# A change to a kernel

A Trainium2 kernel in raw Bass. Each change is traced through the code before it is run; then its result is given, and at the end why.

## The inputs

From the reference program:

~~~python
kernel_name = 'mk_gnn_preln_d2_gnn_r8_2edf58'
~~~

The reference program's inputs, by name, type and shape:

~~~text
x: float32 [12500, 32]
src: int32 [400000]
dst: int32 [400000]
edge_attr_3: float32 [400000, 3]
edge_weight: float32 [400000]
L0_gnn_Wq: float32 [32, 32]
L0_gnn_Wk: float32 [32, 32]
L0_gnn_Wv: float32 [32, 32]
L0_gnn_Wo: float32 [32, 32]
L1_gnn_w1: float32 [1, 64]
L1_gnn_b1: float32 [64]
L1_gnn_w2: float32 [64, 384]
L1_gnn_b2: float32 [384]
~~~

## The kernel

This version passes the check below. Parts that the changes do not touch are left out, as marked.

~~~python
from contextlib import ExitStack
from math import pi, sqrt
import concourse.bass as bass
from concourse import mybir
FP32 = mybir.dt.float32
BF16 = mybir.dt.bfloat16
FP16 = mybir.dt.float16
I32 = mybir.dt.int32
U32 = mybir.dt.uint32
ALU = mybir.AluOpType
ACT = mybir.ActivationFunctionType
AX = mybir.AxisListType
P = 128
# ... lines 14 to 21 left out
T = 54
SLOTS = 3132
CHUNKS = SLOTS // T
PAIRS = CHUNKS // 2
# ... lines 26 to 28 left out
NINE = GROUPS * TRI
PACKS = 3
PACK = T // PACKS
# ... lines 32 to 38 left out
TURN = 2 * PACKS
SCANS = 4
SPC = T // NINE
SPP = SPC // PACKS
# ... lines 43 to 52 left out
HID = 64
VU = 8
JC = 16
COLS = 32
# ... lines 57 to 69 left out
def chain(engine, done, base=0):
# ... lines 71 to 73 left out
    def step(instruction, hold=True):
        count[0] += 1
        instruction.then_inc(done, 1)
        if hold:
            settle()
    step.count, step.settle = count, settle
    return step
def own_block(engine):
    engine.addr_align(alignment=256, offset=0, max_nops=0)
def pairs(engine, body):
    own_block(engine)
    with engine.Fori(0, PAIRS - 1) as i:
        body(i, False)
    body(PAIRS - 1, True)
def pairs_apart(engine, body):
    body(0, True, False)
    with engine.Fori(1, PAIRS - 1) as i:
        body(i, False, False)
    body(PAIRS - 1, False, True)
# ... lines 93 to 95 left out
def build_identity(pool, step, ident):
    step(pool.memset(ident[:, :], 0.0))
    step(pool.affine_select(out=ident[:, :], in_=ident[:, :], compare_op=ALU.not_equal, fill=1.0,
                            base=0, pattern=[[-1, P]], channel_multiplier=1))
def normalise(nc, vec, step, squares, x, h, mean, var, root_asked, root_done, asked):
    step(nc.vector.tensor_reduce(mean[:, :], x, axis=AX.X, op=ALU.add))
# ... lines 102 to 104 left out
    step(nc.vector.tensor_reduce(var[:, :], squares, axis=AX.X, op=ALU.add))
# ... lines 106 to 109 left out
    step(nc.vector.scalar_tensor_tensor(out=h, in0=h, scalar=0.0, in1=spread(var[:, :], D),
                                        op0=ALU.max, op1=ALU.mult))
def prologue(nc, a, k):
    with ExitStack() as ctx:
        sb = lambda name, shape, dt=FP32: ctx.enter_context(nc.sbuf_tensor(name, shape, dt))
        pb = lambda name, shape, dt=FP32: ctx.enter_context(nc.psum_tensor(name, shape, dt))
        sem = lambda name: ctx.enter_context(nc.semaphore(name))
# ... lines 117 to 147 left out
        ident = k["ident"]
        psT = pb("psT", [P, 2, 512])
        psM = pb("psM", [P, BATCH, 512])
        psC = pb("psC", [P, 512])
        x_loaded, w_loaded, samp_loaded = sem("x_loaded"), sem("w_loaded"), sem("samp_loaded")
        q_filled = sem("q_filled")
        pool_done, vec_done, act_done = sem("pool_done"), sem("vec_done"), sem("act_done")
        consts_ready, root_asked, root_done = sem("consts_ready"), sem("root_asked"), sem("root_done")
        staged, turned, hT_ready, projected, q_out, kv_out = (sem(n) for n in (
            "staged", "turned", "hT_ready", "projected", "q_out", "kv_out"))
        onehots, counted, rows_asked, ends_loaded = (sem(n) for n in ("onehots", "counted", "rows_asked", "ends_loaded"))
        rows_here = [sem(f"rows_here{i}") for i in range(PARTS)]
        first_asked, q_spread, tables, ptr_out, table_asked = (sem(n) for n in (
            "first_asked", "q_spread", "tables", "ptr_out", "table_asked"))
        own_here, qfirst_here, lns = sem("own_here"), sem("qfirst_here"), sem("lns")
        hT_free = sem("hT_free")
        with nc.Block(no_gpsimd_drain=True) as block:
# ... lines 165 to 189 left out
            def _(pool):
# ... lines 191 to 198 left out
                build_identity(nc.gpsimd, step, ident)
                pool.wait_ge(rows_asked, 1)
                for b in range(BB):
                    nc.gpsimd.indirect_dma_start(
                        drow[:, b, :], None, a["dst_rows"],
                        bass.IndirectOffsetOnAxis(ap=row_i[:, b:b + 1].bitcast(U32), axis=0),
# ... lines 205 to 207 left out
                for b in range(BLOCKS):
                    if b == BLOCKS - 10:
# ... lines 210 to 212 left out
                        mine_at = bass.IndirectOffsetOnAxis(ap=mine_i[:, :].bitcast(U32), axis=0)
# ... lines 214 to 217 left out
                    nc.gpsimd.indirect_dma_start(
                        a["qexp"], bass.IndirectOffsetOnAxis(ap=first_i[:, b:b + 1].bitcast(U32), axis=0),
# ... lines 220 to 223 left out
            def _(act):
# ... lines 225 to 231 left out
                with act.Fori(0, TURNS) as i:
                    act.wait_ge(turned, i + 1)
                    nc.scalar.activation(hT[:, :, :].rearrange("p g n -> p (g n)"),
                                         psT[:, :, :].rearrange("p a n -> p (a n)")[:, 0:BATCH * P],
                                         ACT.Copy).then_inc(hT_ready, 1)
                    act.wait_ge(projected, i + 1)
                    nc.scalar.activation(
                        q[:, bass.ds(i * (BATCH * GROUP), BATCH * GROUP), :].rearrange("p (g j) c -> p g j c", j=GROUP),
                        psM[:, :, 0:GROUP * 3 * D].rearrange("p g (j c) -> p g j c", j=GROUP)[:, :, :, 0:D],
                        ACT.Copy, scale=1.0 / sqrt(DH)).then_inc(q_out, 1)
            @block.tensor
            def _(pe):
# ... lines 244 to 250 left out
                with pe.Fori(0, TURNS) as i:
                    pe.wait_ge(staged, i + 1)
                    for g in range(BATCH):
                        last = nc.tensor.transpose(psT[:, (g * P) // 512, (g * P) % 512:(g * P) % 512 + P],
                                                   stage[:, g, :], ident[:, :])
# ... lines 256 to 262 left out
            def _(vec):
# ... lines 264 to 273 left out
                step(v.tensor_reduce(part[:, :], above[:, :, :], axis=AX.X, op=ALU.add))
# ... lines 275 to 296 left out
                for g in range(PARTS):
# ... lines 298 to 300 left out
                    step(v.tensor_reduce(ptr[:, at], below[:, :, :], axis=AX.X, op=ALU.add))
# ... lines 302 to 330 left out
def attention(nc, a, k):
    with ExitStack() as ctx:
        sb = lambda name, shape, dt=FP32: ctx.enter_context(nc.sbuf_tensor(name, shape, dt))
        sem = lambda name: ctx.enter_context(nc.semaphore(name))
# ... lines 335 to 356 left out
        frame = [sb(f"frame_out{b}", [P, T, 9]) for b in range(2)]
        sgn, inv, xy = sb("sgn", [P, T]), sb("inv", [P, T]), sb("xy", [P, T])
        zrow = sb("zrow", [2, STATE])
        w1, b1, scale = sb("w1", [P, 1]), sb("b1", [P, 1]), sb("scale", [P, 1])
        w_all, tops, scale0, ones_row = sb("w_all", [P, SLOTS]), sb("tops", [P, 3]), sb("scale0", [1, 1]), sb("ones_row", [1, P])
# ... lines 362 to 365 left out
        src_loaded, dst_loaded, attr_loaded, q_loaded, kv_here, stored = (
            [sem(f"{n}{b}") for b in range(2)] for n in ("src_loaded", "dst_loaded", "attr_loaded", "q_loaded", "kv_here", "stored"))
        kv_free, dst_free, attr_free, q_free = (sem(n) for n in ("kv_free", "dst_free", "attr_free", "q_free"))
        flags_ready, spread_ready, q_scanned, exps_asked, exps_ready = (sem(n) for n in (
            "flags_ready", "spread_ready", "q_scanned", "exps_asked", "exps_ready"))
        sums_ready, sums_copied, rn_asked, rn_ready = (sem(n) for n in ("sums_ready", "sums_copied", "rn_asked", "rn_ready"))
        frame_ready, frame_free = sem("frame_ready"), sem("frame_free")
        w_here, hid_stored = ([sem(f"{n}{q}") for q in range(2)] for n in ("w_here", "hid_stored"))
        w_loaded, scale_steps, scale_back = (sem(n) for n in ("w_loaded2", "scale_steps", "scale_back"))
        units_ready, high_ready, split_done = sem("units_ready"), sem("high_ready"), sem("split_done")
        frame_stored = [sem(f"frame_stored{b}") for b in range(2)]
        vec_done, zrow_set, chunk_begun = sem("vec_done2"), sem("zrow_set"), sem("chunk_begun")
        edges = lambda name: a[name].rearrange("(p s) -> p s", s=SLOTS)
        with nc.Block(no_gpsimd_drain=True) as block:
            @block.sync
            def _(sp):
# ... lines 382 to 385 left out
                def load_w(q, chunk):
                    for h in range(2):
                        sp.dma_start(w_row[q][h * HID:(h + 1) * HID, :],
                                     a["wT"][bass.ds(chunk * (T * P) + (2 * q + h) * PIECE, PIECE)].rearrange("(o n) -> o n", o=1).to_broadcast([HID, PIECE])
                                     ).then_inc(w_here[q], 16)
                def store_units(q, chunk):
                    for h in range(2):
                        frm, to = slice(h * HID, (h + 1) * HID), slice((2 * q + h) * PIECE, (2 * q + h + 1) * PIECE)
                        sp.dma_start(a["hid"][bass.ds(chunk * P, HID), to], high[q][frm, :]).then_inc(hid_stored[q], 16)
                        sp.dma_start(a["hid"][bass.ds(chunk * P + HID, HID), to], low[q][frm, :]).then_inc(hid_stored[q], 16)
# ... lines 396 to 398 left out
                for half in (slice(0, HID), slice(HID, P)):
# ... lines 400 to 403 left out
                def body(i, last):
                    for b in range(2):
# ... lines 406 to 416 left out
                        sp.dma_start(a["frame"].rearrange("(p s) c -> p (s c)", s=SLOTS)[:, bass.ds(at * 9, 9 * T)],
                                     frame[b][:, :, :].rearrange("p t c -> p (t c)")).then_inc(frame_stored[b], 16)
# ... lines 419 to 424 left out
                        sp.sem_inc(frame_free, 1)
                pairs(sp, body)
                for q in range(2):
                    sp.wait_ge(hid_stored[q], 64 * (CHUNKS + 1))
            @block.gpsimd
            def _(pool):
                own_block(pool)
                with pool.Fori(0, PAIRS) as i:
                    for b in range(2):
# ... lines 434 to 436 left out
                        for t in range(T):
                            nc.gpsimd.indirect_dma_start(
                                kv[b][:, t, :], None, a["kv"],
                                bass.IndirectOffsetOnAxis(ap=src_i[b][:, t:t + 1].bitcast(U32), axis=0)).then_inc(kv_here[b], 16)
            @block.tensor
            def _(pe):
                pe.wait_ge(scale_steps, 1)
                for j in range(3):
                    turn = nc.tensor.matmul(psD[0:1, j * P:(j + 1) * P], tops[:, j:j + 1], k["ident"][:, :], start=True, stop=True)
                turn.then_inc(scale_back, 1)
                pe.wait_ge(scale_steps, 2)
                nc.tensor.matmul(psD[:, 512:513], ones_row[:, :], scale0[:, :], start=True, stop=True).then_inc(scale_back, 1)
            @block.scalar
            def _(act):
# ... lines 451 to 455 left out
                def body(i, last):
                    for b in range(2):
# ... lines 458 to 460 left out
                        act.wait_ge(flags_ready, c1)
                        act.wait_ge(q_scanned, c1)
                        nc.scalar.activation(qrun, spread_front(same[:, :], D), ACT.Copy).then_inc(spread_ready, 1)
                        nc.scalar.activation(pen_c[:, :, :], spread_front(pen[:, :], HEADS), ACT.Copy).then_inc(spread_ready, 1)
                        act.wait_ge(q_loaded[b], i * 16 + 16)
                        nc.scalar.activation(qseed[:, :, 1:T1], qin[b][:, :, :].rearrange("p t c -> p c t"), ACT.Copy).then_inc(spread_ready, 1)
                        act.wait_ge(spread_ready, c1 * 3)
                        act.sem_inc(q_free, 1)
                        for q in range(2):
                            act.wait_ge(w_here[q], i * 64 + b * 32 + 32)
                            act.wait_ge(split_done, i * 4 + b * 2 + q + 1)
                            nc.scalar.activation(units, w_row[q][:, :], ACT.Relu, bias=b1[:, :], scale=w1[:, :]).then_inc(units_ready, 1)
                            act.wait_ge(units_ready, i * 4 + b * 2 + q + 1)
                            act.wait_ge(hid_stored[q], i * 128 + b * 64 + 64)
                            nc.scalar.activation(high[q][:, :], units, ACT.Copy).then_inc(high_ready, 1)
# ... lines 476 to 479 left out
                        nc.scalar.activation(decay_c.rearrange("p (h c) t -> p h c t", c=HC),
                                             decay[:, :, :].rearrange("p h (o t) -> p h o t", o=1).to_broadcast([P, HEADS, HC, T1]),
# ... lines 482 to 486 left out
                        nc.scalar.activation(out[b][:, :, 0:SUMS], sums[:, :, 1:T1].rearrange("p c t -> p t c"), ACT.Copy).then_inc(sums_copied, 1)
                        nc.scalar.activation(out[b][:, :, SUMS:STATE], peak[:, :, 1:T1].rearrange("p c t -> p t c"), ACT.Copy).then_inc(sums_copied, 1)
# ... lines 489 to 492 left out
                for b in range(2):
                    act.wait_ge(stored[b], 16 * (PAIRS + 1))
            @block.vector
            def _(vec):
# ... lines 497 to 505 left out
                for primed, n in ((kv_free, 2), (dst_free, 2), (attr_free, 2), (frame_free, 2), (q_scanned, 1), (sums_copied, 2),
                                  (split_done, 1), (hid_stored[0], 64), (hid_stored[1], 64)):
                    vec.sem_inc(primed, n)
                step(v.memset(ones_row[:, :], 1.0))
                vec.wait_ge(w_loaded, 80)
                for j, x in enumerate((w_all, w1, b1)):
                    step(v.tensor_reduce(tops[:, j:j + 1], x[:, :], axis=AX.X, op=ALU.max, apply_absolute_value=True))
                vec.sem_inc(scale_steps, 1)
                vec.wait_ge(scale_back, 1)
                at0 = lambda n: k["tops0"][:, n:n + 1]
                step(v.tensor_reduce(k["tops0"][:, 0:3], psD[0:1, 0:3 * P].rearrange("p (j n) -> p j n", j=3), axis=AX.X, op=ALU.max))
                step(v.tensor_tensor(at0(0), at0(0), at0(1), ALU.mult))
                step(v.tensor_tensor(at0(0), at0(0), at0(2), ALU.add))
                power_of_two(v, step, at0(0))
                step(v.reciprocal(at0(5), at0(0)))
                step(v.tensor_scalar(scale0[:, :], at0(5), TOP, None, ALU.mult))
                vec.sem_inc(scale_steps, 1)
                vec.wait_ge(scale_back, 2)
                step(v.tensor_copy(scale[:, :], psD[:, 512:513]))
                step(v.tensor_scalar(w1[:, :], w1[:, :], scale[:, :], None, ALU.mult))
                step(v.tensor_scalar(b1[:, :], b1[:, :], scale[:, :], None, ALU.mult))
# ... lines 527 to 530 left out
                with vec.Fori(0, PAIRS) as i:
                    step = chain(vec, vec_done, base + i * (2 * steps))
                    for b in range(2):
# ... lines 534 to 537 left out
                        step(v.tensor_reduce(rn[:, :], sq[:, :, :], axis=AX.X, op=ALU.add))
# ... lines 539 to 543 left out
                        vec.sem_inc(flags_ready, 1)
# ... lines 545 to 547 left out
                        vec.wait_ge(frame_free, c1)
                        fr = frame[b]
# ... lines 550 to 579 left out
                        step(v.tensor_reduce(score[:, :, 1:T1], qk[:, :, :, :], axis=AX.X, op=ALU.add))
# ... lines 581 to 589 left out
                        step(v.tensor_tensor(ev[:, :, 0:DH, 1:T1], kv[b][:, :, D:2 * D].rearrange("p t (h d) -> p h d t", d=DH),
                                             weight.rearrange("p h (o t) -> p h o t", o=1).to_broadcast([P, HEADS, DH, T]), ALU.mult))
# ... lines 592 to 596 left out
                vec.wait_ge(sums_copied, CHUNKS * 2 + 2)
def node_attention(nc, a, k):
    with ExitStack() as ctx:
        sb = lambda name, shape, dt=FP32: ctx.enter_context(nc.sbuf_tensor(name, shape, dt))
        pb = lambda name, shape, dt=FP32: ctx.enter_context(nc.psum_tensor(name, shape, dt))
        sem = lambda name: ctx.enter_context(nc.semaphore(name))
# ... lines 603 to 619 left out
        ident = k["ident"]
        psA, psB = pb("psA", [P, 3, P]), pb("psB", [P, 2, SUMS])
        psT = pb("psT3", [P, 2, 512])
        psM = pb("psM3", [P, 2, 512])
        wo_loaded, tail_ready, turned, rows_ready, ex_asked, ex_done, carry_ready, carry_back = (sem(n) for n in (
            "wo_loaded", "tail_ready", "turned3", "rows_ready", "ex_asked", "ex_done", "carry_ready", "carry_back"))
        patch_here, patch_ready, patched = sem("patch_here"), sem("patch_ready"), sem("patched")
        states_here = [sem(f"states_here{i}") for i in range(TURNS)]
        staged, stage_turned, hT_ready, projected, root_asked, root_done, h_ready, h_stored = (sem(n) for n in (
            "staged3", "stage_turned3", "hT_ready3", "projected3", "root_asked3", "root_done3", "h_ready3", "h_stored"))
        vec_done, pool_done = sem("vec_done3"), sem("pool_done3")
        with nc.Block(no_gpsimd_drain=True) as block:
# ... lines 632 to 643 left out
            def _(pool):
                step = chain(pool, pool_done)
                step(nc.gpsimd.memset(wo[:, :, :], 0.0))
                nc.gpsimd.indirect_dma_start(patch[:, :], None, a["state"], bass.IndirectOffsetOnAxis(
                    ap=k["end_i"][:, :].bitcast(U32), axis=0)).then_inc(patch_here, 16)
                pool.wait_ge(patch_ready, 1)
                nc.gpsimd.indirect_dma_start(a["state"], bass.IndirectOffsetOnAxis(
                    ap=k["patch_i"][:, :].bitcast(U32), axis=0), patch[:, :], None,
                    bounds_check=EDGES_PAD - 1, oob_is_err=False).then_inc(patched, 16)
                pool.wait_ge(patched, 16)
                for b in range(BLOCKS):
                    nc.gpsimd.indirect_dma_start(state[:, b, :], None, a["state"], bass.IndirectOffsetOnAxis(
                        ap=k["last_i"][:, b:b + 1].bitcast(U32), axis=0)).then_inc(states_here[b // per_turn], 16)
            @block.scalar
            def _(act):
# ... lines 659 to 663 left out
                for i in range(TURNS):
                    act.wait_ge(stage_turned, i + 1)
                    nc.scalar.activation(hT[:, :, :].rearrange("p g n -> p (g n)"),
                                         psT[:, :, :].rearrange("p a n -> p (a n)")[:, 0:BATCH * P],
                                         ACT.Copy).then_inc(hT_ready, 1)
# ... lines 669 to 671 left out
            def _(pe):
                pe.wait_ge(tail_ready, 1)
                for n in range(3):
                    last = nc.tensor.transpose(psA[0:SUMS, n, :], tail[:, n, :], ident[:, :])
                last.then_inc(turned, 1)
                pe.wait_ge(carry_ready, 1)
                nc.tensor.transpose(psB[:, 0, :], peaks[:, 0:P], ident[0:SUMS, 0:SUMS])
                nc.tensor.transpose(psB[:, 1, :], totals[:, 0:P], ident[0:SUMS, 0:SUMS]).then_inc(carry_back, 1)
                pe.wait_ge(wo_loaded, 16 * GROUP)
                for i in range(TURNS):
                    pe.wait_ge(staged, i + 1)
                    for g in range(BATCH):
                        last = nc.tensor.transpose(psT[:, g // 4, (g % 4) * P:(g % 4 + 1) * P], stage[:, g, :], ident[:, :])
# ... lines 685 to 691 left out
            def _(vec):
# ... lines 693 to 696 left out
                step(v.tensor_copy(tail[:, 2, :], k["whole"][:, :].to_broadcast([P, SUMS])))
# ... lines 698 to 728 left out
                for i in range(TURNS):
# ... lines 730 to 735 left out
                    step(v.tensor_tensor(
                        stage[:, :, :].rearrange("p g (j c) -> p (g j) c", j=GROUP)[:, 0:nb, :].rearrange("p b (h c) -> p b h c", c=DH),
                        st[:, :, :, 0:DH],
                        rden[:, 0:nb, :].rearrange("p b (h o) -> p b h o", o=1).to_broadcast([P, nb, HEADS, DH]), ALU.mult))
# ... lines 740 to 745 left out
                    step(v.tensor_copy(turned_hs[:, at, 0:VU], hs[:, at, 0:VU]))
                    step(v.tensor_copy(turned_hs[:, at, VU:D].rearrange("p b (i u) -> p b u i", i=3),
                                       hs[:, at, VU:D].rearrange("p b (u i) -> p b u i", i=3)))
                    vec.sem_inc(h_ready, 1)
def tensor_product(nc, a, k):
    with ExitStack() as ctx:
        sb = lambda name, shape, dt=FP32: ctx.enter_context(nc.sbuf_tensor(name, shape, dt))
        pb = lambda name, shape, dt=FP32: ctx.enter_context(nc.psum_tensor(name, shape, dt))
        sem = lambda name: ctx.enter_context(nc.semaphore(name))
        P1 = PACK + 1
        GC = NINE * COLS
        stack = sb("stack", [P, 2, 2 * HALF], FP16)
        capped = sb("capped", [P, 2, 2 * HALF], FP16)
        whigh, wlow = sb("whigh", [P, 384], FP16), sb("wlow", [P, 384], FP16)
        tops, tops0, scales0, scales = sb("tops4", [P, 1]), k["tops0"], sb("scales0", [1, 4]), sb("scales", [P, 4])
        ones_row = sb("ones_row4", [1, P])
        src_i = [sb(f"src4_{b}", [P, T], I32) for b in range(2)]
        feat = [sb(f"feat{h}", [P, PACK, D]) for h in range(PACKS)]
        frame = [sb(f"frame{b}", [P, T, 9]) for b in range(2)]
        ops = [sb(f"ops{b}", [P, PACK, 3 * JC]) for b in range(2)]
        parts, back = sb("parts", [P, PACK, 3, 3 * VU]), sb("back", [P, PACK, 3, 3 * VU])
        prod = [sb(f"prod{r}", [P, NINE, JC, COLS]) for r in range(2)]
        red = [sb(f"red{b}", [P, PACK, COLS]) for b in range(2)]
        seed, run = sb("seed", [P, D, P1]), k["run"]
        out = sb("out4", [P, PACK, D])
        raw, new = sb("raw4", [P, 2, 384]), sb("new4", [P, 2, 384])
# ... lines 772 to 779 stand in the diff
        feat_here = [sem(f"feat_here{h}") for h in range(PACKS)]
        feat_free, frame_free, stored = sem("feat_free"), sem("frame_free4"), sem("stored4")
        radial_ready, prod_done, prod_ready, sum_ready, sum_free = (sem(n) for n in (
            "radial_ready", "prod_done", "prod_ready", "sum_ready", "sum_free"))
# ... lines 784 to 789 stand in the diff
                sources = a["src"].rearrange("(p s) -> p s", s=SLOTS)
                frames = a["frame"].rearrange("(p s) c -> p (s c)", s=SLOTS)
                def load_src(b, at):
                    sp.dma_start(src_i[b][:, :], sources[:, bass.ds(at, T)]).then_inc(src_loaded[b], 16)
                def load_frame(b, at):
                    sp.dma_start(frame[b][:, :, :].rearrange("p t c -> p (t c)"), frames[:, bass.ds(at * 9, 9 * T)]).then_inc(frame_here[b], 16)
                def stack_up(r, pack, chunk, h, first=False):
                    if not first:
                        sp.wait_ge(radial_ready, (pack - 1) * GPP)
                    cols = slice(h * 2 * HALF, (h + 1) * 2 * HALF)
                    sp.dma_start(stack[:, r, :], a["hid"][bass.ds(chunk * P, P), cols]).then_inc(stacked[r], 16)
                    sp.dma_start(capped[0:HID, r, :], a["hid"][bass.ds(chunk * P, HID), cols]).then_inc(stacked[r], 16)
                load_src(0, 0)
                load_src(1, T)
                for half in (slice(0, HID), slice(HID, P)):
                    sp.dma_start(raw[half, 0, :], a["w2"]).then_inc(w_loaded, 16)
                sp.dma_start(raw[0:HID, 1, :], a["w2"]).then_inc(w_loaded, 16)
                sp.dma_start(raw[HID:P, 1, :], a["b2"].to_broadcast([HID, 384])).then_inc(w_loaded, 16)
                load_frame(0, 0)
                load_frame(1, T)
                for h in range(PACKS):
                    stack_up(h % 2, h, 0, h, h < 2)
                def body(i, last):
                    for b in range(2):
                        c1 = i * 2 + b + 1
                        if not (last and b == 1):
                            for h in range(PACKS):
                                pack = (b + 1) * PACKS + h
                                stack_up(pack % 2, i * (2 * PACKS) + pack, i * 2 + (b + 1), h)
                        if not last:
                            sp.wait_ge(frame_free, c1)
# ... lines 821 to 823 left out
            def _(pool):
                own_block(pool)
                with pool.Fori(0, PAIRS) as i:
                    for b in range(2):
                        pool.wait_ge(src_loaded[b], i * 16 + 16)
                        for h in range(PACKS):
                            pool.wait_ge(feat_free, i * TURN + b * PACKS + h + 1)
                            pool.sem_inc(pack_begun, 1)
                            for t in range(PACK):
                                nc.gpsimd.indirect_dma_start(
                                    feat[h][:, t, :], None, a["h2"],
                                    bass.IndirectOffsetOnAxis(ap=src_i[b][:, h * PACK + t:h * PACK + t + 1].bitcast(U32), axis=0)).then_inc(feat_here[h], 16)
            @block.tensor
            def _(pe):
                def radial(i, g):
                    pack, slot = g // GPP, g // GPP % 2
                    if g % GPP == 0:
                        pe.wait_ge(stacked[slot], (i + pack // 2) * 32 + 32)
                    pe.wait_ge(prod_done, 3 * (i * (2 * GPP) + g) + 3)
                    for t in range(TRI):
                        at = ((g % GPP) * TRI + t) * P
                        nc.tensor.matmul(psR[:, g % 2, t, 0:384], stack[:, slot, at:at + P], whigh[:, :], start=True, stop=False)
                        last_mm = nc.tensor.matmul(psR[:, g % 2, t, 0:384], capped[:, slot, at:at + P], wlow[:, :], start=False, stop=True)
# ... lines 847 to 854 stand in the diff
                        nc.tensor.matmul(into, ident[:, :], prod[r][:, :, j, :], start=(n == 0), stop=False)
                    pe.wait_ge(prod_ready, q + 1)
                    for j in range(FOLDS[s]):
# ... lines 858 to 866 stand in the diff
                def body(i, last):
                    for s in range(2 * SPP):
                        ahead = (2, GPP) if s % SPP == 0 else (GPP, GPP + 2)
                        for g in range(s // SPP * GPP + ahead[0], s // SPP * GPP + ahead[1]):
                            if not last or g < 2 * GPP:
                                radial(i, g)
                        sums(i, s)
                for i in range(TWO_PACKS):
                    body(i, i == TWO_PACKS - 1)
            @block.scalar
            def _(act):
# ... lines 878 to 883 stand in the diff
                    nc.scalar.activation(ops[j % 2][:, :, 0:VU], feat[j % PACKS][:, :, 0:VU], ACT.Copy).then_inc(ops_copied, 1)
                def turned(i, j):
                    act.wait_ge(turned_ready, i * TURN + j + 1)
                    o = ops[j % 2]
                    nc.scalar.activation(o[:, :, JC:JC + VU], o[:, :, 2 * JC + VU:3 * JC], ACT.Copy, scale=-1.0).then_inc(turned_copied, 1)
                    nc.scalar.activation(o[:, :, 2 * JC:2 * JC + VU], o[:, :, JC + VU:2 * JC], ACT.Copy).then_inc(turned_copied, 1)
                def evict(i, j, s):
                    if s == 0:
# ... lines 892 to 898 stand in the diff
                    nc.scalar.activation(seed[:, 0:VU, 1:P1], red[j % 2][:, :, 0:VU].rearrange("p t u -> p u t"), ACT.Copy).then_inc(seeded, 1)
                    at = j % PACKS * PACK + 1
                    nc.scalar.activation(same_c[:, :, 1:P1], spread_front(
                        k["same"][:, bass.ds(i * 2 + j // PACKS, 1), at:at + PACK].rearrange("p c t -> p (c t)"), VU), ACT.Copy).then_inc(flags_ready, 1)
                def store(i, j):
                    act.wait_ge(scanned, i * (TURN * SCANS) + j * SCANS + SCANS + 1)
                    act.wait_ge(stored, i * (TURN * 16) + j * 16 + 16)
                    nc.scalar.activation(out[:, :, :], run[:, :, 1:P1].rearrange("p c t -> p t c"), ACT.Copy).then_inc(run_copied, 1)
                    act.wait_ge(run_copied, i * TURN + j + 2)
# ... lines 908 to 924 stand in the diff
                            b = j // PACKS
                            act.dma_start(src_i[b][:, :], sources[:, bass.ds(i * (2 * T) + (b + 2) * T, T)]).then_inc(src_loaded[b], 16)
# ... lines 927 to 934 stand in the diff
                act.wait_ge(stored, 16 * (CHUNKS * PACKS + 1))
            @block.vector
            def _(vec):
                v = nc.vector
                for primed, n in ((feat_free, PACKS), (prod_done, 6), (sum_free, 2), (ops_free, 2),
                                  (red_free, 2), (scanned, 1), (run_copied, 1)):
                    vec.sem_inc(primed, n)
                step = chain(vec, vec_done)
                step(v.memset(zrow[:, :], 0.0))
                vec.sem_inc(zrow_set, 1)
                step(v.memset(capped[HID:P, :, :], TOP))
                step(v.memset(ones_row[:, :], 1.0))
                step(v.memset(run[:, :, PACK:P1], 0.0))
                step(v.memset(same_c[:, :, :], 0.0))
                vec.sem_inc(rows_set, 1)
                vec.wait_ge(w_loaded, 64)
                for x in range(2):
                    block_of = lambda lo, n: raw[:, x, lo:lo + n].rearrange("p (u v) -> p u v", u=VU)
                    r11 = raw[:, x, 192:384].rearrange("p (u v f) -> p u v f", u=VU, f=3)
                    to = new[:, x, 0:256].rearrange("p (j u) -> p u j", j=JC)
                    to_xy = new[:, x, 256:384].rearrange("p (j u) -> p u j", j=JC)
                    along, across = to[:, VU:2 * VU, VU:JC], to_xy[:, :, VU:JC]
                    for out_, frm, coef in (
                            (to[:, 0:VU, 0:VU], block_of(0, 64), N0 * C0),
                            (to[:, 0:VU, VU:JC], block_of(64, 64), N0 * C1 / sqrt(3.0)),
                            (to[:, VU:2 * VU, 0:VU], block_of(128, 64), N1 * C1 / sqrt(3.0)),
                            (to_xy[:, :, 0:VU], r11[:, :, :, 1], N1 * C1 / sqrt(6.0)),
                            (along, r11[:, :, :, 2], N1 * C2 * 2.0 / 3.0),
                            (across, r11[:, :, :, 2], -N1 * C2 / 3.0)):
                        step(v.tensor_scalar(out_, frm, coef, None, ALU.mult), hold=False)
                    step.settle()
                    for out_ in (along, across):
                        step(v.scalar_tensor_tensor(out=out_, in0=r11[:, :, :, 0], scalar=N1 * C0 / sqrt(3.0), in1=out_, op0=ALU.mult, op1=ALU.add))
                step(v.tensor_reduce(tops[:, :], new[:, 1, :], axis=AX.X, op=ALU.max, apply_absolute_value=True))
# ... lines 969 to 976 stand in the diff
                step(v.reciprocal(at0(6), at0(3)))
                step(v.tensor_scalar(scales0[:, 1:2], at0(6), TOP, None, ALU.mult))
                step(v.tensor_tensor(scales0[:, 2:3], at0(0), at0(3), ALU.mult))
                step(v.tensor_scalar(scales0[:, 2:3], scales0[:, 2:3], 1.0 / (TOP * TOP), None, ALU.mult))
# ... lines 981 to 987 stand in the diff
                bias, piece = new[HID:P, 1, :], new[HID:P, 0, :]
                step(v.tensor_scalar(bias, bias, scales[HID:P, 3:4], None, ALU.mult))
                step(v.memset(piece, 0.0))
                for j in range(3):
                    step(v.tensor_copy(wlow[HID:P, :], bias))
                    step(v.scalar_tensor_tensor(out=piece, in0=wlow[HID:P, :], scalar=ident[HID:P, HID + j:HID + j + 1], in1=piece, op0=ALU.mult, op1=ALU.add))
# ... lines 994 to 1008 stand in the diff
                    vec.sem_inc(feat_free, 1)
                    add_up = lambda n: v.tensor_reduce(ops[j % 2][:, :, n * JC + VU:(n + 1) * JC], parts[:, :, n, :].rearrange("p t (i u) -> p t u i", i=3),
                                                       axis=AX.X, op=ALU.add)
# ... lines 1012 to 1020 stand in the diff
                    if not (first and j == 0):
                        vec.wait_ge(sum_ready, q - 1)
                    if s == 0:
                        vec.wait_ge(turned_ready, i * TURN + j + 1)
                    for third in range(GROUPS):
                        g = GROUPS * s + third
                        ts = slice(g * TRI, (g + 1) * TRI)
                        vec.wait_ge(radial_ready, i * (TURN * GPP) + j * GPP + g + 1)
                        to = prod[r][:, third * TRI:(third + 1) * TRI, :, :]
                        for lo, n, frm in ((0, 2 * VU, 0), (2 * VU, VU, 256), (3 * VU, VU, 256)):
                            x = max(0, lo // VU - 1)
                            if s == 0 and third == 0 and x == 1:
                                vec.wait_ge(turned_copied, i * (TURN * 2) + j * 2 + 2)
                            v.tensor_tensor(to[:, :, :, lo:lo + n], psR[:, g % 2, :, frm:frm + n * JC].rearrange("p t (j u) -> p t j u", j=JC),
                                            ops[j % 2][:, ts, x * JC:(x + 1) * JC].rearrange("p t (j o) -> p t j o", o=1).to_broadcast([P, TRI, JC, n]),
                                            ALU.mult).then_inc(prod_done, 1)
                def fold(i, j, s):
                    q = i * (TURN * SPP) + j * SPP + s
# ... lines 1039 to 1055 stand in the diff
                    step(v.tensor_tensor(seed[:, VU:D, 1:P1], turn(0), turn(1), ALU.add))
                    step(v.tensor_tensor(seed[:, VU:D, 1:P1], seed[:, VU:D, 1:P1], turn(2), ALU.add), hold=False)
                def scan(step, i, j):
# ... lines 1059 to 1069 stand in the diff
                    step = chain(vec, vec_done, base + i * (TURN * per_pack) - (0 if first else of_finish))
                    for j in range(TURN):
                        begun, more = not (first and j == 0), not (last and j == TURN - 1)
                        products(i, j, 0, first)
                        fold(i, j, 0)
# ... lines 1075 to 1081 stand in the diff
                            rotate(step, i, j + 1)
                            operands(step, i, j + 1)
# ... lines 1084 to 1090 stand in the diff
def node_sums(nc, a, k):
    with ExitStack() as ctx:
        sb = lambda name, shape, dt=FP32: ctx.enter_context(nc.sbuf_tensor(name, shape, dt))
        pb = lambda name, shape, dt=FP32: ctx.enter_context(nc.psum_tensor(name, shape, dt))
        sem = lambda name: ctx.enter_context(nc.semaphore(name))
        per_turn = BATCH * GROUP
        blocks_of = lambda i: min(per_turn, BLOCKS - i * per_turn)
        tail, rows = sb("tail5", [P, 2, D]), sb("rows5", [D, 2, P])
        totals = sb("totals5", [D, P + 1])
        patch = sb("patch5", [P, D])
        state = sb("state5", [P, BLOCKS, D])
        psA, psB = pb("psA5", [P, 2, P]), pb("psB5", [P, D])
        tail_ready, turned, carry_ready, carry_back, patch_here, patch_ready, patched, x_ready, x_stored, vec_done = (
            sem(n) for n in ("tail_ready5", "turned5", "carry_ready5", "carry_back5", "patch_here5", "patch_ready5",
                             "patched5", "x_ready", "x_stored", "vec_done5"))
        sums_here = [sem(f"sums_here{i}") for i in range(TURNS)]
        with nc.Block(no_gpsimd_drain=True) as block:
# ... lines 1108 to 1116 left out
            def _(pool):
                nc.gpsimd.indirect_dma_start(patch[:, :], None, a["state2"], bass.IndirectOffsetOnAxis(
                    ap=k["end_i"][:, :].bitcast(U32), axis=0)).then_inc(patch_here, 16)
                pool.wait_ge(patch_ready, 1)
                nc.gpsimd.indirect_dma_start(a["state2"], bass.IndirectOffsetOnAxis(
                    ap=k["patch_i"][:, :].bitcast(U32), axis=0), patch[:, :], None,
                    bounds_check=EDGES_PAD - 1, oob_is_err=False).then_inc(patched, 16)
                pool.wait_ge(patched, 16)
                for b in range(BLOCKS):
                    nc.gpsimd.indirect_dma_start(state[:, b, :], None, a["state2"], bass.IndirectOffsetOnAxis(
                        ap=k["last_i"][:, b:b + 1].bitcast(U32), axis=0)).then_inc(sums_here[b // per_turn], 16)
            @block.tensor
            def _(pe):
                pe.wait_ge(tail_ready, 1)
                nc.tensor.transpose(psA[0:D, 0, :], tail[:, 0, :], k["ident"][:, :])
                nc.tensor.transpose(psA[0:D, 1, :], tail[:, 1, :], k["ident"][:, :]).then_inc(turned, 1)
                pe.wait_ge(carry_ready, 1)
                nc.tensor.transpose(psB[:, :], totals[:, 0:P], k["ident"][0:D, 0:D]).then_inc(carry_back, 1)
            @block.vector
            def _(vec):
                v = nc.vector
                step = chain(vec, vec_done)
                step(v.tensor_copy(tail[:, 0, :], k["run"][:, :, PACK]))
                step(v.tensor_copy(tail[:, 1, :], k["whole"][:, :].to_broadcast([P, D])))
# ... lines 1141 to 1150 left out
                for i in range(TURNS):
# ... lines 1152 to 1154 left out
                    step(v.tensor_tensor(k["res"][:, at, 0:VU], k["res"][:, at, 0:VU], state[:, at, 0:VU], ALU.add))
                    step(v.tensor_tensor(k["res"][:, at, VU:D].rearrange("p b (u o) -> p b u o", o=3),
                                         k["res"][:, at, VU:D].rearrange("p b (u o) -> p b u o", o=3),
                                         state[:, at, VU:D].rearrange("p b (o u) -> p b u o", o=3), ALU.add))
                    vec.sem_inc(x_ready, 1)
def gnn_kernel(nc, a):
    with ExitStack() as ctx:
        sb = lambda name, shape, dt=FP32: ctx.enter_context(nc.sbuf_tensor(name, shape, dt))
        k = {
            "ident": sb("ident", [P, P]),
# ... lines 1165 to 1172 left out
        k["same"] = sb("same_all", [P, CHUNKS, T + 1])
# ... lines 1174 to 1179 left out
        k["run"] = sb("run", [P, D, PACK + 1])
        tensor_product(nc, a, k)
        node_sums(nc, a, k)
def kernel(x, src, dst, edge_attr_3, edge_weight, L0_gnn_Wq, L0_gnn_Wk, L0_gnn_Wv, L0_gnn_Wo,
# ... lines 1184 to 1193 left out
    arrays = {
# ... lines 1195 to 1203 left out
        "w1": np.asarray(L1_gnn_w1).reshape(HID, 1), "b1": np.asarray(L1_gnn_b1).reshape(HID, 1),
# ... lines 1205 to 1208 left out
    for name, shape in (("kv", (NODES_PAD, 2 * D)), ("q", (NODES_PAD, D)), ("qexp", (EDGES_PAD, D)), ("ptr", (NODES_PAD, 2)),
                        ("state", (EDGES_PAD + 2, STATE)), ("h2", (NODES_PAD, D)), ("frame", (EDGES_PAD, 9)), ("state2", (EDGES_PAD + 1, D))):
        a[name] = nc.dram_tensor(f"scratch_{name}", shape, FP32, kind="Internal").ap()
    a["hid"] = nc.dram_tensor("scratch_hid", (CHUNKS * P, T * P), FP16, kind="Internal").ap()
# ... lines 1213 to 1216 left out
~~~

## The check

Each version is built for the chip and then run in the instruction-level simulator with its race detector on. The run must end, and the outputs must be finite and agree with the reference within bounds. A version can fail by a data race, a semaphore race, a deadlock, NaN or inf, wrong values, a read of memory that it has not written, or a refusal by the build. The simulator fills memory that was never written with NaN and refuses most reads of bytes that still belong to an earlier tile. The race detector takes semaphore waits and drains, with what follows from them, as order. Queue order serves between TensorE's matmuls and transposes, except in the row-tile case below; on another engine it does not order a compute instruction's write after an earlier compute instruction's read, whatever the distance. It also counts as data races, when nothing orders them, two engines on one PSUM bank and 32-partition quadrant, reads included; two matmuls from different row tiles of one tiling mode into one bank and quadrant; and two Pool instructions in which different Q7 cores both read or both write the same 16 partitions, the cores being counted from each operand's start partition. A wait on an engine's compute instruction covers its earlier compute instructions. Most reads of SBUF or PSUM bytes last written under another tensor's name are refused, padding included.

## Change 1, to the kernel above

~~~diff
--- before.py
+++ after.py
@@ -772,8 +772,10 @@
         zrow = sb("zrow4", [1, D])
         ident = k["ident"]
         psR = pb("psR", [P, 2, TRI, 512])
-        psS = pb("psS", [P, SPP, 512])
-        same_c = sb("same_c4", [P, VU, P1])
+        psS = pb("psS", [P, 512])
+        psF = pb("psF", [P, 512])
+        same_c = psF[:, 0:VU * P1].rearrange("p (c t) -> p c t", t=P1)
+        turn_frame = [psF[:, VU * P1 + n * 9 * PACK:VU * P1 + (n + 1) * 9 * PACK].rearrange("p (t c) -> p t c", c=9) for n in range(2)]
         w_loaded, zrow_set, rows_set = sem("w_loaded4"), sem("zrow_set4"), sem("rows_set")
         scales_steps, scales_back = sem("scales_steps"), sem("scales_back")
         src_loaded, frame_here, stacked = ([sem(f"{n}{b}") for b in range(2)] for n in ("src_loaded4", "frame_here", "stacked"))
@@ -784,6 +786,7 @@
         ops_copied, turned_ready, turned_copied, ops_free, flags_ready, red_free, scanned, run_copied = (sem(n) for n in (
             "ops_copied", "turned_ready", "turned_copied", "ops_free", "flags_ready4", "red_free", "scanned", "run_copied"))
         seeded, vec_done, pack_begun = sem("seeded"), sem("vec_done4"), sem("pack_begun")
+        frames_ready = sem("frames_ready4")
         with nc.Block(no_gpsimd_drain=True) as block:
             @block.sync
             def _(sp):
@@ -847,8 +850,8 @@
                     last_mm.then_inc(radial_ready, 1)
                 def sums(i, s):
                     r, q = s % 2, i * (2 * SPP) + s
-                    into = psS[:, s % SPP, 0:GC].rearrange("p (t c) -> p t c", c=COLS)
-                    pe.wait_ge(sum_free, q + 1)
+                    into = psS[:, 0:GC].rearrange("p (t c) -> p t c", c=COLS)
+                    pe.wait_ge(sum_free, q + 2)
                     pe.wait_ge(prod_done, q * (3 * GROUPS) + 3 * GROUPS + 6)
                     order = [j for j in range(FOLDS[s], JC) if not JC // 2 <= j < JC // 2 + FOLDS[s]]
                     for n, j in enumerate(order):
@@ -858,9 +861,9 @@
                         last_mm = nc.tensor.matmul(into, ident[:, :], prod[r][:, :, j, :], start=False, stop=(j == FOLDS[s] - 1))
                     last_mm.then_inc(sum_ready, 1)
                 pe.wait_ge(scales_steps, 1)
-                nc.tensor.matmul(psS[0:1, 0, 0:P], tops[:, :], ident[:, :], start=True, stop=True).then_inc(scales_back, 1)
+                nc.tensor.matmul(psS[0:1, 0:P], tops[:, :], ident[:, :], start=True, stop=True).then_inc(scales_back, 1)
                 pe.wait_ge(scales_steps, 2)
-                nc.tensor.matmul(psS[:, 0, 0:3], ones_row[:, :], scales0[:, 1:4], start=True, stop=True).then_inc(scales_back, 1)
+                nc.tensor.matmul(psS[:, 0:3], ones_row[:, :], scales0[:, 1:4], start=True, stop=True).then_inc(scales_back, 1)
                 pe.wait_ge(scales_steps, 3)
                 radial(0, 0)
                 radial(0, 1)
@@ -878,6 +881,16 @@
                 act.wait_ge(zrow_set, 1)
                 act.dma_start(a["state2"][EDGES_PAD:EDGES_PAD + 1, :], zrow[:, :]).then_inc(stored, 16)
                 sources = a["src"].rearrange("(p s) -> p s", s=SLOTS)
+                def frames(i, j, begun, more):
+                    for n, at, wanted in ((0, j - 1, begun), (1, j + 1, more)):
+                        if wanted:
+                            if n == 1 and at % PACKS == 0:
+                                act.wait_ge(frame_here[at // PACKS % 2], i * 16 + at // TURN * 16 + 16)
+                            slots = at % PACKS * PACK
+                            nc.scalar.activation(turn_frame[n], frame[at // PACKS % 2][:, slots:slots + PACK, :], ACT.Copy).then_inc(frames_ready, 1)
+                    if more and begun and (j - 1) % PACKS == PACKS - 1:
+                        act.wait_ge(frames_ready, i * (2 * TURN) + 2 * j + 1)
+                        act.sem_inc(frame_free, 1)
                 def scalars(i, j):
                     act.wait_ge(feat_here[j % PACKS], i * (2 * 16 * PACK) + (j // PACKS + 1) * (16 * PACK))
                     act.wait_ge(ops_free, i * TURN + j + 1)
@@ -892,7 +905,7 @@
                         act.wait_ge(red_free, i * TURN + j + 1)
                     act.wait_ge(sum_ready, i * (TURN * SPP) + j * SPP + s + 1)
                     nc.scalar.activation(red[j % 2][:, s * NINE:(s + 1) * NINE, :].rearrange("p t c -> p (t c)"),
-                                         psS[:, s, 0:GC], ACT.Copy, scale=scales[:, 2:3]).then_inc(sum_free, 1)
+                                         psS[:, 0:GC], ACT.Copy, scale=scales[:, 2:3]).then_inc(sum_free, 1)
                 def seeds(i, j):
                     act.wait_ge(sum_free, i * (TURN * SPP) + j * SPP + SPP + 2)
                     act.wait_ge(scanned, i * (TURN * SCANS) + j * SCANS + 1)
@@ -908,17 +921,20 @@
                     act.dma_start(a["state2"][0:EDGES_PAD, :].rearrange("(p s) c -> p (s c)", s=SLOTS)[:, bass.ds(i * (TURN * PACK * D) + j * (PACK * D), PACK * D)],
                                   out[:, :, :].rearrange("p t c -> p (t c)")).then_inc(stored, 16)
                 act.wait_ge(rows_set, 1)
+                act.wait_ge(frame_here[0], 16)
                 scalars(0, 0)
                 turned(0, 0)
                 def body(i, first, last):
                     for j in range(TURN):
                         begun, more = not (first and j == 0), not (last and j == TURN - 1)
+                        frames(i, j, begun, more)
                         if begun:
-                            for s in range(SPP):
-                                evict(i, j - 1, s)
+                            evict(i, j - 1, SPP - 1)
                             seeds(i, j - 1)
                         if not (first and j < 2):
                             store(i, j - 2)
+                        for s in range(SPP - 1):
+                            evict(i, j, s)
                         if more:
                             scalars(i, j + 1)
                         if j % PACKS == PACKS - 1 and not last:
@@ -927,8 +943,8 @@
                         if more:
                             turned(i, j + 1)
                 pairs_apart(act, body)
-                for s in range(SPP):
-                    evict(PAIRS - 1, TURN - 1, s)
+                frames(PAIRS, 0, True, False)
+                evict(PAIRS - 1, TURN - 1, SPP - 1)
                 seeds(PAIRS - 1, TURN - 1)
                 store(PAIRS - 1, TURN - 2)
                 store(PAIRS - 1, TURN - 1)
@@ -969,8 +985,8 @@
                 vec.sem_inc(scales_steps, 1)
                 vec.wait_ge(scales_back, 1)
                 at0 = lambda n: tops0[:, n:n + 1]
-                step(v.tensor_reduce(at0(3), psS[0:1, 0, 0:HID], axis=AX.X, op=ALU.max))
-                step(v.tensor_copy(at0(4), psS[0:1, 0, HID:HID + 1]))
+                step(v.tensor_reduce(at0(3), psS[0:1, 0:HID], axis=AX.X, op=ALU.max))
+                step(v.tensor_copy(at0(4), psS[0:1, HID:HID + 1]))
                 step(v.tensor_tensor(at0(4), at0(4), at0(5), ALU.mult))
                 step(v.tensor_tensor(at0(3), at0(3), at0(4), ALU.max))
                 power_of_two(v, step, at0(3))
@@ -981,7 +997,7 @@
                 step(v.tensor_tensor(scales0[:, 3:4], scales0[:, 1:2], at0(5), ALU.mult))
                 vec.sem_inc(scales_steps, 1)
                 vec.wait_ge(scales_back, 2)
-                step(v.tensor_copy(scales[:, 1:4], psS[:, 0, 0:3]))
+                step(v.tensor_copy(scales[:, 1:4], psS[:, 0:3]))
                 step(v.tensor_scalar(new[:, 0, :], new[:, 0, :], scales[:, 1:2], None, ALU.mult))
                 step(v.tensor_copy(whigh[:, :], new[:, 0, :]))
                 step(v.tensor_tensor(wlow[0:HID, :], new[0:HID, 0, :], whigh[0:HID, :], ALU.subtract))
@@ -994,15 +1010,16 @@
                     step(v.tensor_tensor(bias, bias, wlow[HID:P, :], ALU.subtract))
                 step(v.tensor_copy(wlow[HID:P, :], piece))
                 vec.sem_inc(scales_steps, 1)
-                def rotate(step, i, j):
+                def rotate(step, i, j, at=None):
                     f = feat[j % PACKS]
+                    if at is None:
+                        vec.wait_ge(frames_ready, i * (2 * TURN) + 2 * j - 1)
+                        at = turn_frame[1]
                     vec.wait_ge(feat_here[j % PACKS], i * (2 * 16 * PACK) + (j // PACKS + 1) * (16 * PACK))
-                    if j % PACKS == 0:
-                        vec.wait_ge(frame_here[j // PACKS % 2], i * 16 + j // TURN * 16 + 16)
                     for n in range(3):
                         step(v.tensor_tensor(parts[:, :, n, :].rearrange("p t (i u) -> p t i u", i=3),
                                              f[:, :, VU:D].rearrange("p t (i u) -> p t i u", i=3),
-                                             frame_of(j, n).rearrange("p t (i o) -> p t i o", o=1).to_broadcast([P, PACK, 3, VU]), ALU.mult), hold=False)
+                                             at[:, :, n * 3:(n + 1) * 3].rearrange("p t (i o) -> p t i o", o=1).to_broadcast([P, PACK, 3, VU]), ALU.mult), hold=False)
                 def operands(step, i, j):
                     step.settle()
                     vec.wait_ge(ops_copied, i * TURN + j + 1)
@@ -1012,9 +1029,6 @@
                     step(add_up(0), hold=False)
                     step(add_up(1), hold=False)
                     add_up(2).then_inc(turned_ready, 1)
-                def frame_of(j, n):
-                    at = j % PACKS * PACK
-                    return frame[j // PACKS % 2][:, at:at + PACK, n * 3:(n + 1) * 3]
                 def products(i, j, s, first):
                     q = i * (TURN * SPP) + j * SPP + s
                     r = (j * SPP + s) % 2
@@ -1039,17 +1053,17 @@
                     r = (j * SPP + s) % 2
                     vec.wait_ge(prod_done, q * (3 * GROUPS) + 3 * GROUPS + 6)
                     v.tensor_tensor(prod[r][:, :, 0:FOLDS[s], :], prod[r][:, :, 0:FOLDS[s], :], prod[r][:, :, JC // 2:JC // 2 + FOLDS[s], :], ALU.add).then_inc(prod_ready, 1)
-                def rotate_back(step, i, j):
+                def rotate_back(step, i, j, ending):
                     vec.wait_ge(sum_free, i * (TURN * SPP) + j * SPP + SPP + 2)
+                    vec.wait_ge(frames_ready, i * (2 * TURN) + 2 * j + 3 - ending)
+                    vec.wait_ge(flags_ready, i * TURN + j + 1)
                     for n in range(3):
                         step(v.tensor_tensor(back[:, :, n, :].rearrange("p t (o u) -> p t o u", o=3),
                                              red[j % 2][:, :, (n + 1) * VU:(n + 2) * VU].rearrange("p t (o u) -> p t o u", o=1).to_broadcast([P, PACK, 3, VU]),
-                                             frame_of(j, n).rearrange("p t (i o) -> p t i o", o=1).to_broadcast([P, PACK, 3, VU]), ALU.mult), hold=False)
+                                             turn_frame[0][:, :, n * 3:(n + 1) * 3].rearrange("p t (i o) -> p t i o", o=1).to_broadcast([P, PACK, 3, VU]), ALU.mult), hold=False)
                 def add_back(step, i, j):
                     step.settle()
                     vec.sem_inc(red_free, 1)
-                    if j % PACKS == PACKS - 1:
-                        vec.sem_inc(frame_free, 1)
                     vec.wait_ge(scanned, i * (TURN * SCANS) + j * SCANS + 1)
                     step(v.tensor_copy(seed[:, :, 0], run[:, :, PACK]), hold=False)
                     turn = lambda n: back[:, :, n, :].rearrange("p t x -> p x t")
@@ -1059,11 +1073,11 @@
                     flat = lambda x, lo: x[:, lo:lo + VU, :].rearrange("p c t -> p (c t)")
                     step.settle()
                     vec.wait_ge(seeded, i * TURN + j + 1)
-                    vec.wait_ge(flags_ready, i * TURN + j + 1)
                     vec.wait_ge(run_copied, i * TURN + j + 1)
                     for kind in range(SCANS):
                         v.tensor_tensor_scan(flat(run, kind * VU), flat(same_c, 0), flat(seed, kind * VU), 0.0, ALU.mult, ALU.add).then_inc(scanned, 1)
-                rotate(step, 0, 0)
+                vec.wait_ge(frame_here[0], 16)
+                rotate(step, 0, 0, frame[0][:, 0:PACK, :])
                 operands(step, 0, 0)
                 base, per_pack, of_finish = step.count[0], 11, 6
                 def body(i, first, last):
@@ -1075,7 +1089,7 @@
                         products(i, j, 1, first)
                         fold(i, j, 1)
                         if begun:
-                            rotate_back(step, i, j - 1)
+                            rotate_back(step, i, j - 1, 0 if more else 1)
                             add_back(step, i, j - 1)
                             scan(step, i, j - 1)
                         if more:
@@ -1084,7 +1098,7 @@
                         vec.sem_inc(ops_free, 1)
                 pairs_apart(vec, body)
                 step = chain(vec, vec_done, base + (CHUNKS * PACKS - 1) * per_pack)
-                rotate_back(step, PAIRS - 1, TURN - 1)
+                rotate_back(step, PAIRS - 1, TURN - 1, 2)
                 add_back(step, PAIRS - 1, TURN - 1)
                 scan(step, PAIRS - 1, TURN - 1)
                 vec.wait_ge(run_copied, CHUNKS * PACKS + 1)
~~~

### Trace

1. The diff, hunk by hunk.
 - Allocation: `psS` shrinks to `[P, 512]`. A new `psF` holds `same_c` and two `turn_frame` views. `frames_ready` is added.
 - Tensor engine: `sums` writes the single `psS` and waits `sum_free >= q + 2`. The two scale matmuls are re-indexed.
 - Scalar engine: `frames` copies frame data to `psF` and now increments `frame_free`. `evict` is re-indexed, and `evict(j, 0)` moves into turn j. The tail becomes `frames(PAIRS, 0, True, False)`, `evict(..., SPP - 1)`, seeds, stores.
 - Vector engine: scale reads are re-indexed. `rotate` and `rotate_back` read `turn_frame` and wait on `frames_ready`. The `flags_ready` wait moves from `scan` to `rotate_back`. The `frame_free` increment and the `frame_here` wait in `rotate` are removed.

2. Does it fit? PACK = 54/3 = 18 and P1 = 19. The body uses packs of two sums, so SPP = 2, which gives NINE = 9. `products` covers `third * TRI` over GROUPS. With NINE = GROUPS * TRI, and radial(0,0), (0,1) plus the 3*GROUPS counts, TRI = GROUPS = 3 fits. psR takes 2*3 = 6 banks, psS 1 and psF 1: 8 of 8. In psF, same_c takes 8*19 = 152 columns and each frame 162, in all 476 of 512. It fits in one bank.

3. Are the operands legal? The PSUM page allows a VectorE instruction one PSUM tensor input. `rotate` takes `f` from SBUF and `at` from PSUM, `rotate_back` takes `red` from SBUF and `turn_frame[0]`, and the scan takes `same_c` with `seed` in SBUF. Writes to psF are FP32. No Pool or DMA access touches psF. All legal.

4. Is same_c written before it is read? `step(v.memset(same_c[:, :, :], 0.0))` writes all 152 columns, and the Scalar engine starts after `act.wait_ge(rows_set, 1)`. turn_frame is written in full by `frames` before the `frames_ready` waits; step 5 checks those counts.

5. Counts of frames_ready. Turn 0 of i=0 adds 1 (begun is false); every later turn adds 2, so after turn j the total is 12i + 2j + 1.
 - `rotate(i, j+1)` waits 12i + 2(j+1) - 1 = 12i + 2j + 1, exact. At j=5, `rotate(i, 6)` waits 12i + 11, also exact.
 - `rotate_back(i, j-1)` waits 12i + 2(j-1) + 3, the same number.
 - In the last turn 5, only n=0 is written: total 12i + 10. The wait is 8 + 3 - 1 = 10. The tail write makes 11, and the wait is 10 + 3 - 2 = 11. The counts close.

6. Which frame is copied? At j=0 with i>0, at = -1 gives frame[1], slots 36 to 53: the previous pack 5. At j=2, at = 3 waits `frame_here[1] >= 16i + 16`. At j=5, at = 6 gives frame[0] and waits 16i + 32. The load behind that needs frame_free 2i+1, which turn 3 gives after pack 2 is copied. Turn 0 of the next pair gives 2i+2 after, with i now that pair's own index, `frames_ready >= 12i + 1`, its own first copy. SP needs at most 2*PAIRS - 2, and 2*PAIRS - 1 arrive. The initial `rotate(step, 0, 0, frame[0]...)` reads SBUF after `vec.wait_ge(frame_here[0], 16)`.

7. Can the single psS deadlock? sum_free is primed with 2, so sums(q) waits for evictions 0 to q-1. For sums(j, 0) that is evict(j-1, 1), at the front of turn j. For sums(j, 1) it is evict(j, 0), which needs sums(j, 0) and red_free = 6i+j+1, primed 2, i.e. add_back(j-2), done in the turn before. Vector products(j, 1) needs sum_ready through (j-1, 1), met once evict(j-1, 0) has run. rotate_back(j-1) needs evict(j-1, 1) and the flags of j-1, both ahead in turn j. scalars(j+1) follows evict(j, 0), and Vector operands(j+1) comes later still. No cycle appears. sum_free also orders each psS read before the next matmul write.

8. psF is one bank shared by Scalar writes and Vector reads. Any overlap in a 32-partition quadrant is a conflict, so what separates them in a middle turn?
 - Vector does not touch psF in turn j until rotate_back(j-1), which waits for both frames_ready and flags_ready 6i+(j-1)+1. All Scalar psF writes of turn j come before.
 - Vector then reads in rotate_back(j-1), scan(j-1) and rotate(j+1).
 - Scalar's next write is frames(j+1). Before it stands `turned(i, j + 1)`, whose `act.wait_ge(turned_ready, i * TURN + j + 1 + 1)` waits for `add_up(2)`, issued after those reads. A wait on it covers the earlier Vector instructions.
 Middle turns and the seam between pairs are therefore ordered. In turn 0, the memset precedes rows_set.

9. Does that guard hold in the last turn, i = PAIRS-1, j = 5? There `more` is False, so neither `scalars` nor `turned` runs. Scalar issues:
 - frames: turn_frame[0] gets pack 4's frame.
 - evict(4, 1), which waits for sum_ready.
 - seeds(4), which waits `scanned` at 24i + 17, i.e. scan(3).
 - store(3), which waits scanned 24i + 12 + 5 = 24i + 17, again scan(3), plus stored and run_copied, which come from DMA and from itself.
 - evict(5, 0), which waits red_free 6i + 6, i.e. add_back(3), and sum_ready of (5, 0).
 - the tail `frames(PAIRS, 0, True, False)`. Its n=1 branch is unwanted, so no wait is executed. It writes turn_frame[0] immediately.

10. Does sum_ready of (5, 0) imply that rotate_back(4) is finished? The Tensor engine needs prod_done and prod_ready from products(5, 0) and fold(5, 0), plus sum_free. Vector order in that turn is products(5,0), fold(5,0), products(5,1), fold(5,1), rotate_back(4), scan(4). The sum needs only the first two. So rotate_back(4), which reads `turn_frame[0][:, :, n * 3:(n + 1) * 3]`, is unordered with the tail's write of the same 162 columns. scan(4) reads same_c in the same bank with no order either. The later seeds(5) wait on scanned comes after the tail write. This is both a byte overlap and a bank conflict.

11. Could it surface as something else first? If the write lands before the read, pack 4 is rotated with pack 5's frame and values change; the wait `>= 10` is already met and does not prevent this. The race detector judges on the missing order, so the race is reported ahead of the comparison.

12. Weighing: space, legality, counts and middle-turn ordering close. The removal of `turned` in the last turn takes away the only wait that holds Scalar's next psF write behind Vector's reads. The forecast is a data race on psF at the tail frame copy, against the last pair's rotate_back(4) or scan(4).

Verdict before the run: it fails with a data race (chance of passing: 5 in 100).

### Result

The version failed with a data race.

~~~text
PsumBankConflict: PSUM bank conflict (core 0): Activation WRITE(psF) and the earlier DVE READ(psF) both use PSUM bank 7, partitions 0-31, and nothing orders them: the earlier instruction is DVE instruction #8615 and engine Activation is only synchronized with DVE instructions through #8598.
Prior Instruction I-18910 : DVE TensorScalarPtr out=[dt.float32@run_set+456:[[608, 128], [1, 152]]] in=[dt.float32@psF_set:[[512, 128], [1, 152]], 0, dt.float32@seed_set+456:[[608, 128], [1, 152]]] op0=AluOpType.mult reverse0=False op1=AluOpType.add reverse1=False apply_transpose=False is_tensor_scalar_addr=False is_scalar_tensor_tensor=True is_tensor_tensor_scan=True negate_second_output=False  update:S[scanned]++1
Current Instruction I-17414 : ACT Activation out=[dt.float32@psF_set+152:[[512, 128], [1, 162]]] in=[dt.float32@frame1_set+324:[[486, 128], [1, 162]], 0, 1, 0] func=ActivationFunctionType.Copy  update:S[frames_ready4]++1
~~~

## Trying a fix

Steps 9 and 10 found it: the tail `frames(PAIRS, 0, True, False)` copies `frame1_set+324` into `psF_set+152`, while DVE #8615 is scan(4)'s last scan (`run_set+456`), reading same_c in bank 7. Activation is synchronized only through #8598. A repair must hold that copy behind scan(4).

~~~diff
--- before.py
+++ after.py
@@ -944,4 +944,5 @@
                             turned(i, j + 1)
                 pairs_apart(act, body)
+                act.wait_ge(scanned, (CHUNKS * PACKS - 1) * SCANS + 1)
                 frames(PAIRS, 0, True, False)
                 evict(PAIRS - 1, TURN - 1, SPP - 1)
~~~

With 58 chunks the wait is 173 * 4 + 1 = 693, counting the primed one: every scan through pack 4 of the last pair. It covers the earlier rotate_back(4) too. Those scans need only seeds(4), store(3) and evictions already issued, so no cycle arises; seeds(5) waits for the same count. Middle turns stay behind `turned_ready`. The remaining risk is a fault in the single-bank scheme or in left-out lines that the first report hid. Chance of passing: 91 in 100.

The patched version passed the check.

The run confirms that the added wait removes the reported conflict and lets the last pair end with right values; the patched version was not run on a chip. It cures the fault and keeps the change, giving up the overlap of the tail copy, and of the `evict` queued behind it, with pack 4's last reads. Moving the copy behind `seeds(PAIRS - 1, TURN - 1)` would also serve. "need only seeds(4)" is too narrow: rotate_back(4) also waits for `frames_ready`.

## Why change 1 failed

The deciding rule is in the check and in the Trainium skill's PSUM page: two engines on one bank and 32-partition quadrant need an order, even at disjoint columns.

Before the change `same_c` and the frames were read from SBUF, and the tail copy did not exist. Scalar's next write of `same_c` stood behind the `scanned` wait in `seeds`.

A chip could be harmed: the page reports collisions as a hardware error with wrong reads or dropped writes. An early copy would also replace the frame that `rotate_back` still needs.

The trace in hindsight. Steps 9 and 10 decided it: the last turn loses `turned`, and the tail copy then has no order behind pack 4's reads.

Step 6 is false in "its own first copy": the preceding turns end at 12i - 1, so `frames_ready >= 12i + 1` needs both copies of turn 0.

Step 10 is false in "The sum needs only the first two": the Tensor queue also runs `radial` first, which likely needs the first three products of `products(5, 1)`. Counting back from the scan in the message, these end at #8598, still before `rotate_back`.

Step 2 inferred the values of TRI and GROUPS, which are not printed. The message's bank 7 agrees with its eight-bank total. The patched version settles the doubts on counts, deadlock and middle turns for the simulator.

To carry over. When a wait inside a conditional last iteration is what keeps one engine's next write behind another's reads, trace the epilogue separately. Buffers merged into one PSUM bank need that order, even at disjoint columns, wherever two engines reach the same 32-partition quadrant of it.
